# A change to a kernel

A Trainium2 kernel in Tile. Each change is traced through the code before it is run; then its result is given, and at the end why.

## The inputs

From the reference program:

~~~python
kernel_name = 'mk_prb_d2_jaxref_r4_2d12f4'
~~~

The reference program's inputs, by name, type and shape:

~~~text
L0_attn_x: float32 [1, 2048, 512]
L0_attn_Wqkv: float32 [512, 1536]
L0_attn_bqkv: float32 [1536]
L0_attn_Wo: float32 [512, 512]
L0_attn_bo: float32 [512]
L0_ffn_Wg: float32 [2, 512]
L0_ffn_W0a: float32 [1024, 512]
L0_ffn_b0a: float32 [1024]
L0_ffn_W0b: float32 [512, 1024]
L0_ffn_b0b: float32 [512]
L0_ffn_W1a: float32 [1024, 512]
L0_ffn_b1a: float32 [1024]
L0_ffn_W1b: float32 [512, 1024]
L0_ffn_b1b: float32 [512]
L1_attn_log_decay: float32 [16]
L1_attn_Wq: float32 [512, 512]
L1_attn_Wk: float32 [512, 512]
L1_attn_Wv: float32 [512, 512]
L1_attn_Wo: float32 [512, 512]
L1_attn_Wg1: float32 [512, 32]
L1_attn_Wg2: float32 [32, 512]
L1_attn_norm_w: float32 [512]
L1_ffn_w1: float32 [1408, 512]
L1_ffn_w2: float32 [1408, 512]
L1_ffn_w3: float32 [512, 1408]
~~~

## The kernel

This version passes the check below.

~~~python
from contextlib import ExitStack
import concourse.bass as bass
import concourse.tile as tile
from concourse import mybir
from concourse.bass import ds, ts
from concourse.masks import make_identity
from concourse._compat import with_exitstack
F32 = mybir.dt.float32
F32R = mybir.dt.float32r
AF = mybir.ActivationFunctionType
ALU = mybir.AluOpType
AX = mybir.AxisListType
PSUM = bass.MemoryType.PSUM
P = 128
N = 2048
H = 512
KC = H // P
NT = N // P
SB = 512
NSB = N // SB
LB = 256
TPS = SB // P
NH = 16
HD = H // NH
HPG = P // HD
NG = NH // HPG
F0 = 1024
FC0 = F0 // P
F1 = 1408
FC1 = F1 // P
LN_EPS = 1e-5
RMS_EPS = 1e-5
Q_EPS = 1e-8
MASKED = -1e30
SLOPES = [1.0 / 2 ** (k / 2) for k in range(NH)]
@with_exitstack
def block_kernel(
    ctx: ExitStack,
    tc: tile.TileContext,
    x: bass.AP,
    Wqkv: bass.AP,
    bqkv: bass.AP,
    Wo0: bass.AP,
    bo: bass.AP,
    WgT: bass.AP,
    W0aT: bass.AP,
    b0a: bass.AP,
    W0bT: bass.AP,
    b0b: bass.AP,
    W1aT: bass.AP,
    b1a: bass.AP,
    W1bT: bass.AP,
    b1b: bass.AP,
    ld: bass.AP,
    Wq: bass.AP,
    Wk: bass.AP,
    Wv: bass.AP,
    Wo1: bass.AP,
    Wg1: bass.AP,
    Wg2: bass.AP,
    norm_w: bass.AP,
    w1T: bass.AP,
    w2T: bass.AP,
    w3T: bass.AP,
    out: bass.AP,
):
    nc = tc.nc
    ctx.enter_context(nc.allow_non_contiguous_dma(reason="bias and decay vectors laid along partitions"))
    const = ctx.enter_context(tc.tile_pool(name="const", bufs=1))
    resid = ctx.enter_context(tc.tile_pool(name="resid", bufs=1))
    wide = ctx.enter_context(tc.tile_pool(name="wide", bufs=1))
    lnp = ctx.enter_context(tc.tile_pool(name="lnp", bufs=2))
    psa = ctx.enter_context(tc.tile_pool(name="psa", bufs=4, space=PSUM))
    psb = ctx.enter_context(tc.tile_pool(name="psb", bufs=2, space=PSUM))
    psc = ctx.enter_context(tc.tile_pool(name="psc", bufs=2, space=PSUM))
    def ps_a():
        return psa.tile([P, 512], F32, tag="a", name="ps_a")
    def ps_b():
        return psb.tile([P, 512], F32, tag="b", name="ps_b")
    def ps_c():
        return psc.tile([P, 512], F32, tag="c", name="ps_c")
    xr = [resid.tile([P, H], F32, tag=f"x{t}", name=f"x{t}") for t in range(NT)]
    def load_x(tiles):
        for t in tiles:
            nc.sync.dma_start(out=xr[t], in_=x[ts(t, P), :])
    load_x(range(TPS))
    ident = const.tile([P, P], F32, tag="ident", name="ident")
    make_identity(nc, ident)
    neg_half = const.tile([P, NH], F32, tag="neg_half", name="neg_half")
    nc.gpsimd.memset(neg_half, -0.5)
    def columns(ap, n, tag):
        t = const.tile([P, n], F32, tag=tag, name=tag)
        nc.gpsimd.dma_start(out=t, in_=ap.rearrange("(c p) -> p c", p=P))
        return t
    def rows(pool, ap, tag):
        t = pool.tile([P, ap.shape[0]], F32, tag=tag, name=tag)
        nc.gpsimd.dma_start(out=t, in_=ap.partition_broadcast(P))
        return t
    def layernorm_T(t, xT, tl):
        stats = lnp.tile([P, 6], F32, tag="stats", name="stats")
        nc.vector.bn_stats(stats, xr[t])
        mv = lnp.tile([P, 2], F32, tag="mv", name="mv")
        nc.vector.bn_aggr(mv, stats)
        ve = lnp.tile([P, 1], F32, tag="ve", name="ve")
        nc.vector.tensor_scalar(ve, mv[:, 1:2], LN_EPS, None, ALU.add)
        rstd = lnp.tile([P, 1], F32, tag="rstd", name="rstd")
        nc.gpsimd.tensor_tensor(rstd, ve, neg_half[:, 0:1], ALU.pow)
        xn = lnp.tile([P, H], F32, tag="xn", name="xn")
        nc.vector.tensor_scalar(xn, xr[t], mv[:, 0:1], rstd, ALU.subtract, ALU.mult)
        pt = ps_b()
        for c in range(KC):
            nc.tensor.transpose(pt[:, ts(c, P)], xn[:, ts(c, P)], ident)
        nc.scalar.copy(xT[:, :, ts(tl, P)], pt.rearrange("p (c n) -> p c n", c=KC))
    xnT = []
    with tc.tile_pool(name="fw", bufs=1) as fw, tc.tile_pool(name="fh", bufs=1) as fh, tc.tile_pool(
        name="ft", bufs=3
    ) as ft:
        wg = fw.tile([P, KC, 2], F32, tag="wg", name="wg")
        nc.sync.dma_start(out=wg, in_=WgT.rearrange("(c p) e -> p c e", p=P))
        wa, wb = [], []
        for e, (a, b) in enumerate(((W0aT, W0bT), (W1aT, W1bT))):
            at = fw.tile([P, KC, F0], F32, tag=f"wa{e}", name=f"wa{e}")
            for c in range(KC):
                nc.sync.dma_start(out=at[:, c, :], in_=a[ts(c, P), :])
            bt = fw.tile([P, FC0, H], F32, tag=f"wb{e}", name=f"wb{e}")
            for c in range(0, FC0, 2):
                nc.sync.dma_start(
                    out=bt[:, c : c + 2, :], in_=b[ds(c * P, 2 * P), :].rearrange("(c p) h -> p c h", p=P)
                )
            wa.append(at)
            wb.append(bt)
        load_x(range(TPS, NT))
        ba = [columns(b0a, FC0, "b0a"), columns(b1a, FC0, "b1a")]
        bb = [rows(fw, b0b, "b0b"), rows(fw, b1b, "b1b")]
        bo_r = rows(fw, bo, "bo")
        for sb in range(NSB):
            xT = wide.tile([P, KC, SB], F32, tag=f"w{sb}", name=f"xnT{sb}")
            xnT.append(xT)
            masks = []
            for tl in range(TPS):
                t = sb * TPS + tl
                layernorm_T(t, xT, tl)
                nc.gpsimd.tensor_tensor(xr[t], xr[t], bo_r, ALU.add)
                pg = ps_b()
                for c in range(KC):
                    nc.tensor.matmul(
                        pg[:, 0:2], xT[:, c, ts(tl, P)], wg[:, c, :], start=(c == 0), stop=(c == KC - 1)
                    )
                lg = ft.tile([P, 2], F32, tag="lg", name="lg", bufs=2)
                nc.vector.tensor_copy(lg, pg[:, 0:2])
                mk = ft.tile([P, 2], F32, tag=f"mk{tl}", name="mk", bufs=2)
                nc.vector.tensor_tensor(mk[:, 0:1], lg[:, 0:1], lg[:, 1:2], ALU.is_ge)
                nc.vector.tensor_scalar(mk[:, 1:2], mk[:, 0:1], -1.0, 1.0, ALU.mult, ALU.add)
                masks.append(mk)
            for e in range(2):
                hT = fh.tile([P, FC0, SB], F32, tag=f"h{e}", name=f"hT{e}")
                for f in range(FC0):
                    ph = ps_a()
                    for c in range(KC):
                        nc.tensor.matmul(
                            ph, wa[e][:, c, ts(f, P)], xT[:, c, :], start=(c == 0), stop=(c == KC - 1)
                        )
                    if e == 0:
                        nc.scalar.activation(hT[:, f, :], ph, AF.Gelu, bias=ba[0][:, f : f + 1])
                    else:
                        nc.vector.tensor_scalar(hT[:, f, :], ph, ba[1][:, f : f + 1], 0.0, ALU.add, ALU.max)
                for tl in range(TPS):
                    t = sb * TPS + tl
                    po = ps_c()
                    for f in range(FC0):
                        nc.tensor.matmul(
                            po, hT[:, f, ts(tl, P)], wb[e][:, f, :], start=(f == 0), stop=(f == FC0 - 1)
                        )
                    oe = ft.tile([P, H], F32, tag="oe", name="oe")
                    nc.vector.tensor_tensor(oe, po, bb[e], ALU.add)
                    nc.vector.scalar_tensor_tensor(
                        xr[t], oe, masks[tl][:, e : e + 1], xr[t], ALU.mult, ALU.add
                    )
    with tc.tile_pool(name="ac", bufs=1) as ac, tc.tile_pool(name="aw", bufs=2) as aw, tc.tile_pool(
        name="aq", bufs=1
    ) as aq, tc.tile_pool(name="ab", bufs=1) as ab, tc.tile_pool(name="asr", bufs=6) as asr, tc.tile_pool(
        name="apt", bufs=4
    ) as apt, tc.tile_pool(name="asm", bufs=6) as asm:
        bqk = columns(bqkv[0 : 2 * H], 2 * NG, "bqk")
        bv = rows(ac, bqkv[2 * H : 3 * H], "bv")
        scale = float(1.0 / HD**0.5)
        for g in range(NG):
            w3 = aw.tile([P, KC, 3, P], F32, tag="wqkv", name="wqkv", bufs=1)
            for k in range(3):
                nc.sync.dma_start(
                    out=w3[:, :, k, :],
                    in_=Wqkv[:, ds(k * H + g * P, P)].rearrange("(c p) e -> p c e", p=P),
                )
            wo = aw.tile([P, H], F32, tag="wo", name="wo")
            nc.sync.dma_start(out=wo, in_=Wo0[ts(g, P), :])
            qT = aq.tile([P, N], F32, tag="qT", name="qT")
            kT = aq.tile([P, N], F32, tag="kT", name="kT")
            v = aq.tile([P, NT, P], F32, tag="v", name="v")
            for sb in range(NSB):
                pq = ps_a()
                for c in range(KC):
                    nc.tensor.matmul(pq, w3[:, c, 0, :], xnT[sb][:, c, :], start=(c == 0), stop=(c == KC - 1))
                nc.vector.tensor_scalar(qT[:, ts(sb, SB)], pq, bqk[:, g : g + 1], scale, ALU.add, ALU.mult)
                pk = ps_a()
                for c in range(KC):
                    nc.tensor.matmul(pk, w3[:, c, 1, :], xnT[sb][:, c, :], start=(c == 0), stop=(c == KC - 1))
                nc.scalar.activation(kT[:, ts(sb, SB)], pk, AF.Identity, bias=bqk[:, NG + g : NG + g + 1])
                pv = ps_a()
                for tl in range(TPS):
                    for c in range(KC):
                        nc.tensor.matmul(
                            pv[:, ts(tl, P)],
                            xnT[sb][:, c, ts(tl, P)],
                            w3[:, c, 2, :],
                            start=(c == 0),
                            stop=(c == KC - 1),
                        )
                nc.vector.tensor_tensor(
                    v[:, ts(sb, TPS), :],
                    pv.rearrange("p (t e) -> p t e", t=TPS),
                    bv[:, ts(g, P)].unsqueeze(1).to_broadcast([P, TPS, P]),
                    ALU.add,
                )
            bias = []
            for hh in range(HPG):
                bt = ab.tile([P, N], F32, tag=f"bias{hh}", name=f"bias{hh}")
                nc.gpsimd.iota(
                    bt, pattern=[[1, N]], base=P - N, channel_multiplier=-1, allow_small_or_imprecise_dtypes=True
                )
                nc.gpsimd.affine_select(
                    out=bt[:, N - P :],
                    in_=bt[:, N - P :],
                    pattern=[[-1, P]],
                    compare_op=ALU.is_ge,
                    fill=MASKED,
                    base=0,
                    channel_multiplier=1,
                )
                nc.vector.tensor_scalar(bt, bt, SLOPES[g * HPG + hh], None, ALU.mult)
                bias.append(bt)
            def scores(ib, heads):
                nj = ib + 1
                nch = (nj + 3) // 4
                off = N - nj * P
                srow = [asr.tile([P, N], F32, tag="srow", name="srow") for _ in heads]
                mx = [asm.tile([P, 4], F32, tag="mx", name="mx") for _ in heads]
                for ch in range(nch):
                    w = min(512, nj * P - ch * 512)
                    cols = ds(ch * 512, w)
                    pss = []
                    for hh in heads:
                        hp = ds(hh * HD, HD)
                        ps = ps_a()
                        nc.tensor.matmul(ps[:, 0:w], qT[hp, ts(ib, P)], kT[hp, cols], start=True, stop=True)
                        pss.append(ps)
                    for i, hh in enumerate(heads):
                        nc.vector.tensor_tensor_reduce(
                            out=srow[i][:, cols],
                            in0=pss[i][:, 0:w],
                            in1=bias[hh][:, ds(off + ch * 512, w)],
                            scale=1.0,
                            scalar=-3e38,
                            op0=ALU.add,
                            op1=ALU.max,
                            accum_out=mx[i][:, ch : ch + 1],
                        )
                for i in range(len(heads)):
                    nm = asm.tile([P, 1], F32, tag="nm", name="nm")
                    nc.vector.tensor_reduce(nm, mx[i][:, 0:nch], AX.X, ALU.max, negate=True)
                    den = asm.tile([P, 1], F32, tag="den", name="den")
                    row = srow[i][:, 0 : nj * P]
                    nc.scalar.activation(row, row, AF.Exp, bias=nm, accum_out=den)
                    rden = asm.tile([P, 1], F32, tag="rden", name="rden")
                    nc.vector.reciprocal(rden, den)
                    nc.vector.tensor_scalar(row, row, rden, None, ALU.mult)
                return srow
            def values(ib, heads, srow, po):
                nj = ib + 1
                for q4 in range((nj + 3) // 4):
                    nb = min(4, nj - q4 * 4)
                    pTs = []
                    for i in range(len(heads)):
                        pt = ps_b()
                        for k in range(nb):
                            nc.tensor.transpose(pt[:, ts(k, P)], srow[i][:, ts(q4 * 4 + k, P)], ident)
                        pT = apt.tile([P, 512], F32, tag="pT", name="pT")
                        if i == 0:
                            nc.scalar.copy(pT[:, 0 : nb * P], pt[:, 0 : nb * P])
                        else:
                            nc.vector.tensor_copy(pT[:, 0 : nb * P], pt[:, 0 : nb * P])
                        pTs.append(pT)
                    for k in range(nb):
                        jb = q4 * 4 + k
                        for i, hh in enumerate(heads):
                            hp = ds(hh * HD, HD)
                            nc.tensor.matmul(
                                po[hp, 0:P], v[:, jb, hp], pTs[i][:, ts(k, P)], start=(jb == 0), stop=(jb == ib)
                            )
            def project(ib, po):
                aoT = asm.tile([P, P], F32, tag="aoT", name="aoT", bufs=2)
                nc.scalar.copy(aoT, po[:, 0:P])
                py = ps_c()
                nc.tensor.matmul(py, aoT, wo, start=True, stop=True)
                nc.vector.tensor_tensor(xr[ib], py, xr[ib], ALU.add)
            units = [(ib, pair) for ib in range(NT) for pair in range(HPG // 2)]
            ready = scores(0, (0, 1))
            for n, (ib, pair) in enumerate(units):
                now = ready
                if n + 1 < len(units):
                    nib, npair = units[n + 1]
                    ready = scores(nib, (2 * npair, 2 * npair + 1))
                if pair == 0:
                    po = ps_c()
                values(ib, (2 * pair, 2 * pair + 1), now, po)
                if pair == HPG // 2 - 1:
                    project(ib, po)
    wproj = []
    for i, wsrc in enumerate((Wq, Wk, Wv, Wo1)):
        wt = wide.tile([P, KC, H], F32, tag=f"w{i}", name=f"wproj{i}")
        nc.sync.dma_start(out=wt, in_=wsrc.rearrange("(c p) e -> p c e", p=P))
        wproj.append(wt)
    wq, wk, wv, wo = wproj
    wg1 = const.tile([P, KC, HD], F32, tag="wg1", name="wg1")
    nc.sync.dma_start(out=wg1, in_=Wg1.rearrange("(c p) e -> p c e", p=P))
    wg2 = const.tile([HD, H], F32, tag="wg2", name="wg2")
    nc.sync.dma_start(out=wg2, in_=Wg2)
    nw = columns(norm_w, KC, "nw")
    for c in range(KC):
        nc.vector.tensor_scalar(wo[:, c, :], wo[:, c, :], nw[:, c : c + 1], None, ALU.mult)
    w123p = ctx.enter_context(tc.tile_pool(name="w123", bufs=1))
    xn2p = ctx.enter_context(tc.tile_pool(name="xn2", bufs=1))
    ones = const.tile([P, P], F32, tag="ones", name="ones")
    nc.gpsimd.memset(ones, 1.0)
    def quantize(wsrc, m, per, pool, raw, tag):
        n = wsrc.shape[0] // P
        wq = pool.tile([P, n, m], F32R, tag=tag, name=tag)
        parts = [(c, min(per, n - c)) for c in range(0, n, per)]
        sums = raw.tile([P, len(parts)], F32, tag="sums", name="sums")
        def stream(c, k):
            wr = raw.tile([P, per, m], F32, tag="raw", name="raw", bufs=2)
            nc.sync.dma_start(
                out=wr[:, 0:k, :], in_=wsrc[ds(c * P, k * P), :].rearrange("(c p) h -> p c h", p=P)
            )
            return wr
        for i, (c, k) in enumerate(parts):
            wr = stream(c, k)
            nc.vector.tensor_reduce(
                sums[:, i : i + 1],
                wr[:, 0:k, :].rearrange("p c h -> p (c h)"),
                AX.X,
                ALU.add,
                apply_absolute_value=True,
            )
        col = raw.tile([P, 1], F32, tag="col", name="col")
        nc.vector.tensor_reduce(col, sums, AX.X, ALU.add)
        pz = ps_b()
        nc.tensor.matmul(pz[:, 0:1], ones, col, start=True, stop=True)
        cut = raw.tile([P, 2], F32, tag="cut", name="cut")
        nc.vector.tensor_scalar(cut[:, 0:1], pz[:, 0:1], 1.0 / (H * F1), Q_EPS, ALU.mult, ALU.add)
        nc.vector.tensor_scalar(cut[:, 1:2], cut[:, 0:1], -0.5, None, ALU.mult)
        nc.vector.tensor_scalar(cut[:, 0:1], cut[:, 0:1], 0.5, None, ALU.mult)
        for c, k in parts:
            wr = stream(c, k)
            q = wq[:, c : c + k, :]
            nc.vector.tensor_scalar(q, wr[:, 0:k, :], cut[:, 1:2], None, ALU.is_lt)
            nc.vector.scalar_tensor_tensor(q, wr[:, 0:k, :], cut[:, 0:1], q, ALU.is_gt, ALU.subtract)
        return wq
    with tc.tile_pool(name="lc", bufs=1) as lc, tc.tile_pool(name="lq", bufs=1) as lq, tc.tile_pool(
        name="lt", bufs=2
    ) as lt:
        ldr = rows(lc, ld, "ldr")
        ldc = lc.tile([P, NG], F32, tag="ldc", name="ldc")
        ld_hg = ld.rearrange("(g hh) -> hh g", hh=HPG)
        for hh in range(HPG):
            nc.gpsimd.dma_start(out=ldc[ts(hh, HD), :], in_=ld_hg[hh].partition_broadcast(HD))
        diff = lc.tile([P, P], F32, tag="diff", name="diff")
        nc.gpsimd.iota(
            diff, pattern=[[1, P]], base=0, channel_multiplier=-1, allow_small_or_imprecise_dtypes=True
        )
        nc.vector.tensor_scalar(diff, diff, 0.0, None, ALU.max)
        dT = lc.tile([P, HPG, NG, P], F32, tag="dT", name="dT")
        for h in range(NH):
            dst = dT[:, h % HPG, h // HPG, :]
            nc.scalar.activation(dst, diff, AF.Exp, scale=ldr[:, h : h + 1])
            nc.gpsimd.affine_select(
                out=dst, in_=dst, pattern=[[1, P]], compare_op=ALU.is_ge, fill=0.0, base=0, channel_multiplier=-1
            )
        cp1 = lc.tile([P, P], F32, tag="cp1", name="cp1")
        nc.gpsimd.iota(
            cp1, pattern=[[1, P]], base=1, channel_multiplier=0, allow_small_or_imprecise_dtypes=True
        )
        qdec = lc.tile([P, NG, P], F32, tag="qdec", name="qdec")
        for g in range(NG):
            nc.scalar.activation(qdec[:, g, :], cp1, AF.Exp, scale=ldc[:, g : g + 1])
        rest = lc.tile([P, 1], F32, tag="rest", name="rest")
        nc.gpsimd.iota(
            rest, pattern=[[1, 1]], base=P - 1, channel_multiplier=-1, allow_small_or_imprecise_dtypes=True
        )
        kdec = lc.tile([P, NH], F32, tag="kdec", name="kdec")
        nc.scalar.activation(kdec, ldr, AF.Exp, scale=rest)
        cdec = lc.tile([P, NG], F32, tag="cdec", name="cdec")
        nc.scalar.activation(cdec, ldc, AF.Exp, scale=float(P))
        own = lc.tile([P, P], F32, tag="own", name="own")
        nc.gpsimd.memset(own, 0.0)
        for hh in range(HPG):
            nc.gpsimd.memset(own[ts(hh, HD), ts(hh, HD)], 1.0)
        rms_eps = lc.tile([P, 1], F32, tag="rms_eps", name="rms_eps")
        nc.gpsimd.memset(rms_eps, RMS_EPS)
        S = lc.tile([P, NG, P], F32, tag="S", name="S")
        nc.gpsimd.memset(S, 0.0)
        xn2T = []
        for lb in range(N // LB):
            sb, base = lb * LB // SB, lb * LB % SB
            if base == 0:
                xn2T.append(xn2p.tile([P, KC, SB], F32, tag=f"xn2{sb}", name=f"xn2T{sb}"))
            xT = xn2T[sb][:, :, ds(base, LB)]
            for tl in range(LB // P):
                layernorm_T(lb * LB // P + tl, xT, tl)
            if lb == 2:
                w1 = quantize(w1T, F1, 1, w123p, lc, "w1")
            qT = lq.tile([P, NG, LB], F32, tag="qT", name="qT")
            kT = lq.tile([P, NG, LB], F32, tag="kT", name="kT")
            for dst, w in ((qT, wq), (kT, wk)):
                for g in range(NG):
                    pp = ps_a()
                    for c in range(KC):
                        nc.tensor.matmul(
                            pp[:, 0:LB], w[:, c, ts(g, P)], xT[:, c, :], start=(c == 0), stop=(c == KC - 1)
                        )
                    nc.scalar.activation(dst[:, g, :], pp[:, 0:LB], AF.Silu)
            v = lq.tile([P, LB // P, H], F32, tag="v", name="v")
            for tl in range(LB // P):
                pp = ps_a()
                for c in range(KC):
                    nc.tensor.matmul(pp, xT[:, c, ts(tl, P)], wv[:, c, :], start=(c == 0), stop=(c == KC - 1))
                nc.scalar.activation(v[:, tl, :], pp, AF.Silu)
            pg1 = ps_a()
            for c in range(KC):
                nc.tensor.matmul(pg1[0:HD, 0:LB], wg1[:, c, :], xT[:, c, :], start=(c == 0), stop=(c == KC - 1))
            g1T = lq.tile([HD, LB], F32, tag="g1T", name="g1T")
            nc.vector.tensor_copy(g1T, pg1[0:HD, 0:LB])
            sg = lq.tile([P, NG, LB], F32, tag="sg", name="sg")
            for g in range(NG):
                pp = ps_a()
                nc.tensor.matmul(pp[:, 0:LB], wg2[:, ts(g, P)], g1T, start=True, stop=True)
                nc.scalar.activation(sg[:, g, :], pp[:, 0:LB], AF.Sigmoid)
            for tl in range(LB // P):
                t = lb * LB // P + tl
                tok = ts(tl, P)
                qd = lt.tile([P, NG, P], F32, tag="qd", name="qd")
                nc.gpsimd.tensor_tensor(qd, qT[:, :, tok], qdec, ALU.mult)
                pk = ps_b()
                for g in range(NG):
                    nc.tensor.transpose(pk[:, ts(g, P)], kT[:, g, tok], ident)
                kd = lt.tile([P, H], F32, tag="kd", name="kd")
                nc.vector.tensor_tensor(
                    kd.rearrange("p (h d) -> p h d", h=NH),
                    pk.rearrange("p (h d) -> p h d", h=NH),
                    kdec.unsqueeze(2).to_broadcast([P, NH, HD]),
                    ALU.mult,
                )
                pss = [ps_a() for _ in range(HPG)]
                for g in range(NG):
                    for hh in range(HPG):
                        hp = ds(hh * HD, HD)
                        nc.tensor.matmul(
                            pss[hh][:, ts(g, P)], kT[hp, g, tok], qT[hp, g, tok], start=True, stop=True
                        )
                sT = []
                for hh in range(HPG):
                    st = lt.tile([P, NG, P], F32, tag=f"sT{hh}", name=f"sT{hh}", bufs=1)
                    nc.vector.tensor_tensor(
                        st, pss[hh].rearrange("p (g c) -> p g c", g=NG), dT[:, hh, :, :], ALU.mult
                    )
                    sT.append(st)
                po = ps_c()
                for g in range(NG):
                    nc.tensor.matmul(po[:, ts(g, P)], S[:, g, :], qd[:, g, :], start=True, stop=False)
                    for hh in range(HPG):
                        nc.tensor.matmul(
                            po[ts(hh, HD), ts(g, P)],
                            v[:, tl, ds(g * P + hh * HD, HD)],
                            sT[hh][:, g, :],
                            start=False,
                            stop=True,
                        )
                if t < NT - 1:
                    pkv = ps_b()
                    for g in range(NG):
                        nc.tensor.matmul(
                            pkv[:, ts(g, P)], kd[:, ts(g, P)], v[:, tl, ts(g, P)], start=True, stop=True
                        )
                    kv = lt.tile([P, NG, P], F32, tag="kv", name="kv")
                    nc.vector.tensor_tensor(
                        kv,
                        pkv.rearrange("p (g e) -> p g e", g=NG),
                        own.unsqueeze(1).to_broadcast([P, NG, P]),
                        ALU.mult,
                    )
                    for g in range(NG):
                        nc.vector.scalar_tensor_tensor(
                            S[:, g, :], S[:, g, :], cdec[:, g : g + 1], kv[:, g, :], ALU.mult, ALU.add
                        )
                og = lt.tile([P, NG, P], F32, tag="og", name="og")
                nc.vector.tensor_tensor(og, po.rearrange("p (g c) -> p g c", g=NG), sg[:, :, tok], ALU.mult)
                sq = lt.tile([P, H], F32, tag="sq", name="sq", bufs=1)
                ogf = og.rearrange("p g c -> p (g c)")
                nc.gpsimd.tensor_tensor(sq, ogf, ogf, ALU.mult)
                pm = ps_b()
                nc.tensor.matmul(pm, own, sq, start=True, stop=True)
                rms = lt.tile([P, H], F32, tag="rms", name="rms", bufs=1)
                nc.scalar.activation(rms, pm, AF.Sqrt, bias=rms_eps, scale=1.0 / HD)
                nc.vector.reciprocal(rms, rms)
                onT = lt.tile([P, NG, P], F32, tag="onT", name="onT")
                nc.vector.tensor_tensor(onT.rearrange("p g c -> p (g c)"), ogf, rms, ALU.mult)
                py = ps_c()
                for c in range(KC):
                    nc.tensor.matmul(py, onT[:, c, :], wo[:, c, :], start=(c == 0), stop=(c == KC - 1))
                nc.vector.tensor_tensor(xr[t], py, xr[t], ALU.add)
    with tc.tile_pool(name="bc", bufs=1) as bc, tc.tile_pool(name="bh", bufs=1) as bh, tc.tile_pool(
        name="bt", bufs=2
    ) as btp:
        w2 = quantize(w2T, F1, 1, bc, btp, "w2")
        w3 = quantize(w3T, H, 3, bc, btp, "w3")
        for sb in range(NSB):
            xs = [
                wide.tile([P, KC, SB], F32R, tag=f"w{2 * (sb % 2) + i}", name=f"xs{i}{sb}") for i in range(2)
            ]
            nc.gpsimd.tensor_copy(xs[0], xn2T[sb])
            nc.vector.tensor_tensor(xs[1], xn2T[sb], xs[0], ALU.subtract)
            py = [ps_c(), ps_c(), ps_b(), ps_b()]
            def outputs(f, hid):
                for tl in range(TPS):
                    for i in range(2):
                        nc.tensor.matmul(
                            py[tl],
                            hid[i][:, ts(tl, P)],
                            w3[:, f, :],
                            start=(f == 0 and i == 0),
                            stop=(f == FC1 - 1 and i == 1),
                        )
            before = None
            for f in range(FC1):
                p1 = ps_a()
                p2 = ps_a()
                for pp, w in ((p1, w1), (p2, w2)):
                    for c in range(KC):
                        for i in range(2):
                            nc.tensor.matmul(
                                pp,
                                w[:, c, ts(f, P)],
                                xs[i][:, c, :],
                                start=(c == 0 and i == 0),
                                stop=(c == KC - 1 and i == 1),
                            )
                s1 = btp.tile([P, SB], F32, tag="s1", name="s1")
                nc.scalar.activation(s1, p1, AF.Sigmoid)
                hf = btp.tile([P, SB], F32, tag="hf", name="hf")
                nc.vector.tensor_tensor(hf, p2, s1, ALU.mult)
                hid = [bh.tile([P, SB], F32R, tag=f"hid{i}", name=f"hid{i}", bufs=3) for i in range(2)]
                nc.scalar.copy(hid[0], hf)
                nc.vector.tensor_tensor(hid[1], hf, hid[0], ALU.subtract)
                if before is not None:
                    outputs(f - 1, before)
                before = hid
            outputs(FC1 - 1, before)
            for tl in range(TPS):
                t = sb * TPS + tl
                yo = btp.tile([P, H], F32, tag="yo", name="yo")
                nc.vector.tensor_tensor(yo, py[tl], xr[t], ALU.add)
                nc.sync.dma_start(out=out[ts(t, P), :], in_=yo)
_INS = [
    ("L0_attn_x", False),
    ("L0_attn_Wqkv", False),
    ("L0_attn_bqkv", False),
    ("L0_attn_Wo", False),
    ("L0_attn_bo", False),
    ("L0_ffn_Wg", True),
    ("L0_ffn_W0a", True),
    ("L0_ffn_b0a", False),
    ("L0_ffn_W0b", True),
    ("L0_ffn_b0b", False),
    ("L0_ffn_W1a", True),
    ("L0_ffn_b1a", False),
    ("L0_ffn_W1b", True),
    ("L0_ffn_b1b", False),
    ("L1_attn_log_decay", False),
    ("L1_attn_Wq", False),
    ("L1_attn_Wk", False),
    ("L1_attn_Wv", False),
    ("L1_attn_Wo", False),
    ("L1_attn_Wg1", False),
    ("L1_attn_Wg2", False),
    ("L1_attn_norm_w", False),
    ("L1_ffn_w1", True),
    ("L1_ffn_w2", True),
    ("L1_ffn_w3", True),
]
def kernel(**inputs):
    import numpy as _np
    import concourse.bacc as _bacc
    import concourse.tile as _tile
    from concourse import mybir as _mybir
    from concourse.bass_utils import run_bass_kernel_spmd as _run
    nc = _bacc.Bacc("TRN2", target_bir_lowering=False, num_devices=1)
    arrays, args = {}, []
    for name, transposed in _INS:
        a = _np.asarray(inputs[name])
        if name == "L0_attn_x":
            a = a.reshape(N, H)
        a = _np.ascontiguousarray(a.T if transposed else a)
        arrays[f"in_{name}_dram"] = a
        args.append(nc.dram_tensor(f"in_{name}_dram", a.shape, _mybir.dt.from_np(a.dtype), kind="ExternalInput").ap())
    args.append(nc.dram_tensor("out_0_dram", (N, H), F32, kind="ExternalOutput").ap())
    with _tile.TileContext(nc) as tc:
        block_kernel(tc, *args)
    r = _run(nc, [arrays], core_ids=[0])
    return r.results[0]["out_0_dram"].reshape(1, N, H)
~~~

## The check

Each version is built for the chip and then run in the instruction-level simulator with its race detector on. The run must end, and the outputs must be finite and agree with the reference within bounds. A version can fail by a data race, a semaphore race, a deadlock, NaN or inf, wrong values, a read of memory that it has not written, or a refusal by the build. The simulator fills memory that was never written with NaN and refuses most reads of bytes that still belong to an earlier tile. Tile gives a tile its slot at its first write; tiles of one tag take their slots in the order in which the code first writes them, while other ready work may be reordered; a deadlock over slots is found when the kernel is built. The race detector takes semaphore waits and drains, with what follows from them, as order. Queue order serves between TensorE's matmuls and transposes, except in the row-tile case below; on another engine it does not order a compute instruction's write after an earlier compute instruction's read, whatever the distance. It also counts as data races, when nothing orders them, two engines on one PSUM bank and 32-partition quadrant, reads included; two matmuls from different row tiles of one tiling mode into one bank and quadrant; and two Pool instructions in which different Q7 cores both read or both write the same 16 partitions, the cores being counted from each operand's start partition. A wait on an engine's compute instruction covers its earlier compute instructions. Most reads of SBUF or PSUM bytes last written under another tensor's name are refused, padding included.

## Change 1, to the kernel above

~~~diff
--- before.py
+++ after.py
@@ -176,35 +176,135 @@
                     nc.vector.scalar_tensor_tensor(
                         xr[t], oe, masks[tl][:, e : e + 1], xr[t], ALU.mult, ALU.add
                     )
-    with tc.tile_pool(name="ac", bufs=1) as ac, tc.tile_pool(name="aw", bufs=2) as aw, tc.tile_pool(
-        name="aq", bufs=1
-    ) as aq, tc.tile_pool(name="ab", bufs=1) as ab, tc.tile_pool(name="asr", bufs=6) as asr, tc.tile_pool(
-        name="apt", bufs=4
-    ) as apt, tc.tile_pool(name="asm", bufs=6) as asm:
+    with tc.tile_pool(name="ac", bufs=1) as ac, tc.tile_pool(name="aw", bufs=1) as aw, tc.tile_pool(
+        name="ast", bufs=1
+    ) as ast, tc.tile_pool(name="apt", bufs=8) as apt, tc.tile_pool(name="asm", bufs=2) as asm:
         bqk = columns(bqkv[0 : 2 * H], 2 * NG, "bqk")
         bv = rows(ac, bqkv[2 * H : 3 * H], "bv")
         scale = float(1.0 / HD**0.5)
-        for g in range(NG):
-            w3 = aw.tile([P, KC, 3, P], F32, tag="wqkv", name="wqkv", bufs=1)
+        TW = SB + P
+        dist = ac.tile([P, TW], F32, tag="dist", name="dist")
+        nc.gpsimd.iota(
+            dist, pattern=[[1, TW]], base=0, channel_multiplier=-1, allow_small_or_imprecise_dtypes=True
+        )
+        nc.gpsimd.affine_select(
+            out=dist[:, SB:],
+            in_=dist[:, SB:],
+            pattern=[[-1, P]],
+            compare_op=ALU.is_ge,
+            fill=MASKED,
+            base=0,
+            channel_multiplier=1,
+        )
+        miss = ac.tile([P, TPS, 4], F32, tag="miss", name="miss")
+        nc.gpsimd.iota(
+            miss[:, :, 0:3],
+            pattern=[[0, TPS], [SB, 3]],
+            base=-3 * SB - SB // 2,
+            channel_multiplier=1,
+            allow_small_or_imprecise_dtypes=True,
+        )
+        nc.gpsimd.iota(
+            miss[:, :, 3:4],
+            pattern=[[P, TPS], [0, 1]],
+            base=-SB - SB // 2,
+            channel_multiplier=1,
+            allow_small_or_imprecise_dtypes=True,
+        )
+        kpos = ac.tile([P, NT], F32, tag="kpos", name="kpos")
+        nc.gpsimd.iota(
+            kpos,
+            pattern=[[P, NT]],
+            base=-12 * P - SB // 2,
+            channel_multiplier=1,
+            allow_small_or_imprecise_dtypes=True,
+        )
+        kbias = ac.tile([P, NH, NT], F32, tag="kbias", name="kbias")
+        for h in range(NH):
+            nc.vector.tensor_scalar(kbias[:, h, :], kpos, SLOPES[h], None, ALU.mult)
+        pick32 = asm.tile([P, HPG, P], F32, tag="junk", name="pick32", bufs=1)
+        nc.gpsimd.memset(pick32, 0.0)
+        for base in (0, -HPG):
+            nc.gpsimd.affine_select(
+                out=pick32,
+                in_=pick32,
+                pattern=[[-1, HPG], [0, P]],
+                compare_op=ALU.not_equal,
+                fill=1.0,
+                base=base,
+                channel_multiplier=1,
+            )
+        pick = ac.tile([P, HPG, P], F32R, tag="pick", name="pick")
+        nc.vector.tensor_copy(pick, pick32)
+        later32 = asm.tile([P, P], F32, tag="junk", name="later32", bufs=1)
+        nc.gpsimd.memset(later32, 0.0)
+        nc.gpsimd.affine_select(
+            out=later32,
+            in_=later32,
+            pattern=[[1, P]],
+            compare_op=ALU.is_ge,
+            fill=MASKED,
+            base=0,
+            channel_multiplier=-1,
+        )
+        later = ac.tile([P, P], F32R, tag="later", name="later")
+        nc.vector.tensor_copy(later, later32)
+        ident_r = ac.tile([P, P], F32R, tag="ident_r", name="ident_r")
+        nc.vector.tensor_copy(ident_r, ident)
+        mq = ac.tile([P, TPS, P], F32, tag="mq", name="mq")
+        nc.gpsimd.memset(mq, 0.0)
+        group = {}
+        unit = {}
+        def open_group(g):
+            w3 = aw.tile([P, KC, 3, P], F32, tag="wqkv", name="wqkv")
             for k in range(3):
                 nc.sync.dma_start(
                     out=w3[:, :, k, :],
                     in_=Wqkv[:, ds(k * H + g * P, P)].rearrange("(c p) e -> p c e", p=P),
                 )
             wo = aw.tile([P, H], F32, tag="wo", name="wo")
-            nc.sync.dma_start(out=wo, in_=Wo0[ts(g, P), :])
-            qT = aq.tile([P, N], F32, tag="qT", name="qT")
-            kT = aq.tile([P, N], F32, tag="kT", name="kT")
-            v = aq.tile([P, NT, P], F32, tag="v", name="v")
-            for sb in range(NSB):
-                pq = ps_a()
-                for c in range(KC):
-                    nc.tensor.matmul(pq, w3[:, c, 0, :], xnT[sb][:, c, :], start=(c == 0), stop=(c == KC - 1))
-                nc.vector.tensor_scalar(qT[:, ts(sb, SB)], pq, bqk[:, g : g + 1], scale, ALU.add, ALU.mult)
-                pk = ps_a()
-                for c in range(KC):
-                    nc.tensor.matmul(pk, w3[:, c, 1, :], xnT[sb][:, c, :], start=(c == 0), stop=(c == KC - 1))
-                nc.scalar.activation(kT[:, ts(sb, SB)], pk, AF.Identity, bias=bqk[:, NG + g : NG + g + 1])
+            for k, hh in enumerate((0, 2, 1, 3)):
+                nc.sync.dma_start(out=wo[ts(k, HD), :], in_=Wo0[ds(g * P + hh * HD, HD), :])
+            bias, gone = [], ac.tile([P, HPG, TPS, 4], F32, tag="gone", name="gone", bufs=2)
+            for hh in range(HPG):
+                slope = SLOPES[g * HPG + hh] / scale
+                bt = ac.tile([P, TW], F32, tag=f"bias{hh}", name=f"bias{hh}")
+                nc.vector.tensor_scalar(bt, dist, slope, None, ALU.mult)
+                nc.vector.tensor_scalar(gone[:, hh], miss, slope, None, ALU.mult)
+                bias.append(bt)
+            group[g] = {"w3": w3, "wo": wo, "bias": bias, "gone": gone, "K": {}, "v": {}}
+        def project(g, sb):
+            gr = group[g]
+            w3 = gr["w3"]
+            def stack(k, pp):
+                b = bqk[:, k * NG + g : k * NG + g + 1]
+                hi = ast.tile([P, SB], F32R, tag=f"hi{k}", name=f"hi{k}")
+                nc.scalar.activation(hi, pp, AF.Identity, bias=b)
+                lo = ast.tile([P, SB], F32R, tag=f"lo{k}", name=f"lo{k}")
+                nc.vector.scalar_tensor_tensor(lo, pp, b, hi, ALU.add, ALU.subtract)
+                st = ast.tile(
+                    [P, HPG, SB], F32R, tag=f"st{k}", name=("Qs", "Ks")[k], bufs=(2, 5)[k]
+                )
+                for r, half in enumerate(((hi, hi, lo, lo), (hi, lo, hi, lo))[k]):
+                    for hh in range(HPG):
+                        nc.sync.dma_start(
+                            out=st[ts(r, HD), hh, :].bitcast(F32), in_=half[ts(hh, HD), :].bitcast(F32)
+                        )
+                return st
+            def qk(k):
+                def step():
+                    pp = ps_a()
+                    for c in range(KC):
+                        nc.tensor.matmul(
+                            pp, w3[:, c, k, :], xnT[sb][:, c, :], start=(c == 0), stop=(c == KC - 1)
+                        )
+                    st = stack(k, pp)
+                    if k == 0:
+                        unit[g, sb] = {"Q": st}
+                    else:
+                        gr["K"][sb] = st
+                return step
+            def values():
                 pv = ps_a()
                 for tl in range(TPS):
                     for c in range(KC):
@@ -215,105 +315,168 @@
                             start=(c == 0),
                             stop=(c == KC - 1),
                         )
-                nc.vector.tensor_tensor(
-                    v[:, ts(sb, TPS), :],
-                    pv.rearrange("p (t e) -> p t e", t=TPS),
-                    bv[:, ts(g, P)].unsqueeze(1).to_broadcast([P, TPS, P]),
-                    ALU.add,
-                )
-            bias = []
-            for hh in range(HPG):
-                bt = ab.tile([P, N], F32, tag=f"bias{hh}", name=f"bias{hh}")
-                nc.gpsimd.iota(
-                    bt, pattern=[[1, N]], base=P - N, channel_multiplier=-1, allow_small_or_imprecise_dtypes=True
-                )
-                nc.gpsimd.affine_select(
-                    out=bt[:, N - P :],
-                    in_=bt[:, N - P :],
-                    pattern=[[-1, P]],
-                    compare_op=ALU.is_ge,
-                    fill=MASKED,
-                    base=0,
-                    channel_multiplier=1,
-                )
-                nc.vector.tensor_scalar(bt, bt, SLOPES[g * HPG + hh], None, ALU.mult)
-                bias.append(bt)
-            def scores(ib, heads):
-                nj = ib + 1
-                nch = (nj + 3) // 4
-                off = N - nj * P
-                srow = [asr.tile([P, N], F32, tag="srow", name="srow") for _ in heads]
-                mx = [asm.tile([P, 4], F32, tag="mx", name="mx") for _ in heads]
-                for ch in range(nch):
-                    w = min(512, nj * P - ch * 512)
-                    cols = ds(ch * 512, w)
-                    pss = []
-                    for hh in heads:
-                        hp = ds(hh * HD, HD)
-                        ps = ps_a()
-                        nc.tensor.matmul(ps[:, 0:w], qT[hp, ts(ib, P)], kT[hp, cols], start=True, stop=True)
-                        pss.append(ps)
-                    for i, hh in enumerate(heads):
-                        nc.vector.tensor_tensor_reduce(
-                            out=srow[i][:, cols],
-                            in0=pss[i][:, 0:w],
-                            in1=bias[hh][:, ds(off + ch * 512, w)],
-                            scale=1.0,
-                            scalar=-3e38,
-                            op0=ALU.add,
-                            op1=ALU.max,
-                            accum_out=mx[i][:, ch : ch + 1],
-                        )
-                for i in range(len(heads)):
-                    nm = asm.tile([P, 1], F32, tag="nm", name="nm")
-                    nc.vector.tensor_reduce(nm, mx[i][:, 0:nch], AX.X, ALU.max, negate=True)
-                    den = asm.tile([P, 1], F32, tag="den", name="den")
-                    row = srow[i][:, 0 : nj * P]
-                    nc.scalar.activation(row, row, AF.Exp, bias=nm, accum_out=den)
-                    rden = asm.tile([P, 1], F32, tag="rden", name="rden")
-                    nc.vector.reciprocal(rden, den)
-                    nc.vector.tensor_scalar(row, row, rden, None, ALU.mult)
-                return srow
-            def values(ib, heads, srow, po):
-                nj = ib + 1
-                for q4 in range((nj + 3) // 4):
-                    nb = min(4, nj - q4 * 4)
-                    pTs = []
-                    for i in range(len(heads)):
-                        pt = ps_b()
-                        for k in range(nb):
-                            nc.tensor.transpose(pt[:, ts(k, P)], srow[i][:, ts(q4 * 4 + k, P)], ident)
-                        pT = apt.tile([P, 512], F32, tag="pT", name="pT")
-                        if i == 0:
-                            nc.scalar.copy(pT[:, 0 : nb * P], pt[:, 0 : nb * P])
-                        else:
-                            nc.vector.tensor_copy(pT[:, 0 : nb * P], pt[:, 0 : nb * P])
-                        pTs.append(pT)
-                    for k in range(nb):
-                        jb = q4 * 4 + k
-                        for i, hh in enumerate(heads):
-                            hp = ds(hh * HD, HD)
-                            nc.tensor.matmul(
-                                po[hp, 0:P], v[:, jb, hp], pTs[i][:, ts(k, P)], start=(jb == 0), stop=(jb == ib)
-                            )
-            def project(ib, po):
-                aoT = asm.tile([P, P], F32, tag="aoT", name="aoT", bufs=2)
-                nc.scalar.copy(aoT, po[:, 0:P])
-                py = ps_c()
-                nc.tensor.matmul(py, aoT, wo, start=True, stop=True)
-                nc.vector.tensor_tensor(xr[ib], py, xr[ib], ALU.add)
-            units = [(ib, pair) for ib in range(NT) for pair in range(HPG // 2)]
-            ready = scores(0, (0, 1))
-            for n, (ib, pair) in enumerate(units):
-                now = ready
-                if n + 1 < len(units):
-                    nib, npair = units[n + 1]
-                    ready = scores(nib, (2 * npair, 2 * npair + 1))
-                if pair == 0:
-                    po = ps_c()
-                values(ib, (2 * pair, 2 * pair + 1), now, po)
-                if pair == HPG // 2 - 1:
-                    project(ib, po)
+                v = ast.tile([P, TPS, 2, 3, HD], F32, tag="v", name="v", bufs=5)
+                nc.gpsimd.memset(v[:, :, :, 1, :], 1.0)
+                for half in range(2):
+                    nc.vector.tensor_tensor(
+                        v[:, :, :, 2 * half, :],
+                        pv.rearrange("p (t h d) -> p t h d", t=TPS, h=HPG)[:, :, 2 * half : 2 * half + 2, :],
+                        bv[:, ds(g * P + half * 2 * HD, 2 * HD)]
+                        .rearrange("p (h d) -> p h d", h=2)
+                        .unsqueeze(1)
+                        .to_broadcast([P, TPS, 2, HD]),
+                        ALU.add,
+                    )
+                gr["v"][sb] = v
+            return [qk(1), qk(0), values]
+        def maxima(g, sb):
+            un, gr = unit[g, sb], group[g]
+            mx = asm.tile([P, HPG, TPS, 4], F32, tag="mx", name="mx")
+            def one(hh, il, ch):
+                def step():
+                    w = SB if ch < sb else (il + 1) * P
+                    off = 0 if ch < sb else TW - w
+                    ps = ps_a()
+                    nc.tensor.matmul(
+                        ps[:, 0:w], un["Q"][:, hh, ts(il, P)], gr["K"][ch][:, hh, 0:w], start=True, stop=True
+                    )
+                    junk = asm.tile([P, SB], F32, tag="junk", name="junk", bufs=1)
+                    c = 3 - sb + ch
+                    nc.vector.tensor_tensor_reduce(
+                        out=junk[:, 0:w],
+                        in0=ps[:, 0:w],
+                        in1=gr["bias"][hh][:, ds(off, w)],
+                        scale=1.0,
+                        scalar=-3e38,
+                        op0=ALU.add,
+                        op1=ALU.max,
+                        accum_out=mx[:, hh, il, c : c + 1],
+                    )
+                return step
+            def close():
+                lo = 3 - sb
+                nc.vector.tensor_tensor(mx[:, :, :, lo:], mx[:, :, :, lo:], gr["gone"][:, :, :, lo:], ALU.add)
+                nm = asm.tile([P, HPG, TPS], F32, tag="nm", name="nm")
+                nc.vector.tensor_reduce(nm, mx[:, :, :, lo:], AX.X, ALU.max, negate=True)
+                nh = asm.tile([P, HPG, TPS], F32R, tag="nh", name="nh")
+                nc.vector.tensor_copy(nh, nm)
+                for half in range(2):
+                    dst = mq[:, :, half * HPG : (half + 1) * HPG].rearrange("p t h -> p h t")
+                    if half == 0:
+                        nc.vector.tensor_copy(dst, nh)
+                    else:
+                        nc.vector.tensor_tensor(dst, nm, nh, ALU.subtract)
+                pm = ps_a()
+                for il in range(TPS):
+                    nc.tensor.transpose(pm[:, ts(il, P)], mq[:, il, :], ident)
+                mr = asm.tile([P, SB], F32R, tag="mr", name="mr")
+                nc.scalar.copy(mr, pm)
+                un["mr"] = mr
+            steps = [one(hh, il, ch) for ch in range(sb + 1) for hh in range(HPG) for il in range(TPS)]
+            return steps + [close]
+        def attend(g, sb):
+            un, gr = unit[g, sb], group[g]
+            nj = TPS * (sb + 1)
+            pT = {}
+            po = []
+            def expo(jb, hh):
+                def step():
+                    r = max(0, jb - TPS * sb)
+                    cols = ds(r * P, SB - r * P)
+                    ps = ps_b()
+                    nc.tensor.matmul(
+                        ps[:, cols],
+                        gr["K"][jb // TPS][:, hh, ts(jb % TPS, P)],
+                        un["Q"][:, hh, cols],
+                        start=True,
+                        stop=False,
+                    )
+                    if jb >= TPS * sb:
+                        nc.tensor.matmul(ps[:, ts(r, P)], ident_r, later, start=False, stop=False)
+                    nc.tensor.matmul(ps[:, cols], pick[:, hh, :], un["mr"][:, cols], start=False, stop=True)
+                    pt = apt.tile([P, SB], F32, tag="pT", name="pT")
+                    rel = jb - TPS * sb + 12
+                    nc.scalar.activation(
+                        pt[:, cols],
+                        ps[:, cols],
+                        AF.Exp,
+                        bias=kbias[:, g * HPG + hh, rel : rel + 1],
+                        scale=scale,
+                    )
+                    pT[jb, hh] = pt
+                return step
+            def weigh(jb):
+                def step():
+                    if jb == 0:
+                        po.extend([ps_c(), ps_c()])
+                    r = max(0, jb - TPS * sb)
+                    cols = ds(r * P, SB - r * P)
+                    v = gr["v"][jb // TPS][:, jb % TPS].rearrange("p b k d -> p (b k d)")
+                    for hh, at in enumerate((0, 3 * HD, HD, 4 * HD)):
+                        nc.tensor.matmul(
+                            po[hh // 2][ds(64 * (hh % 2), 64), cols],
+                            v[:, ds(at, 2 * HD)],
+                            pT.pop((jb, hh))[:, cols],
+                            start=(jb == 0),
+                            stop=(jb == nj - 1),
+                        )
+                return step
+            def norm():
+                den = asm.tile([P, SB], F32, tag="den", name="den", bufs=1)
+                rows_of = ((0, 0, HD), (1, HD, 0), (0, 2 * HD, 3 * HD), (1, 3 * HD, 2 * HD))
+                for bank, at, sums in rows_of:
+                    nc.scalar.copy(den[ds(at, HD), :], po[bank][ds(sums, HD), :])
+                nc.vector.reciprocal(den, den)
+                aoT = asm.tile([P, SB], F32, tag="aoT", name="aoT", bufs=1)
+                for bank, at, _ in rows_of:
+                    nc.vector.tensor_tensor(
+                        aoT[ds(at, HD), :], po[bank][ds(at, HD), :], den[ds(at, HD), :], ALU.mult
+                    )
+                un["aoT"] = aoT
+            def out_proj(il):
+                def step():
+                    t = sb * TPS + il
+                    py = ps_a()
+                    nc.tensor.matmul(py, un["aoT"][:, ts(il, P)], gr["wo"], start=True, stop=True)
+                    nc.vector.tensor_tensor(xr[t], py, xr[t], ALU.add)
+                return step
+            steps = []
+            for jb in range(nj):
+                steps += [expo(jb, hh) for hh in range(HPG)]
+                if jb:
+                    steps.append(weigh(jb - 1))
+            steps += [weigh(nj - 1), norm]
+            return steps, [out_proj(il) for il in range(TPS)]
+        units = [(g, sb) for g in range(NG) for sb in range(NSB)]
+        def prepare(n):
+            g, sb = units[n]
+            if sb == 0:
+                open_group(g)
+            for s in project(g, sb):
+                yield s
+            for s in maxima(g, sb):
+                yield s
+        for s in prepare(0):
+            s()
+        late = []
+        for n, (g, sb) in enumerate(units):
+            steps, tail = attend(g, sb)
+            other = prepare(n + 1) if n + 1 < len(units) else iter(())
+            n_other = 3 + 16 * (units[n + 1][1] + 1) + 1 if n + 1 < len(units) else 0
+            todo = late
+            done = 0
+            for i, s in enumerate(steps):
+                s()
+                if i >= 4 and todo:
+                    todo.pop(0)()
+                while done < n_other * (i + 1) // len(steps):
+                    next(other)()
+                    done += 1
+            for s in other:
+                s()
+            late = todo + tail
+        for s in late:
+            s()
     wproj = []
     for i, wsrc in enumerate((Wq, Wk, Wv, Wo1)):
         wt = wide.tile([P, KC, H], F32, tag=f"w{i}", name=f"wproj{i}")
~~~

### Trace

1. Hunks in order.
   - Pools: `aq`, `ab`, `asr` go and `ast` comes; `aw` drops to bufs=1 and `apt` rises to 8.
   - Constants added: `dist`, `miss`, `kpos`, `kbias`, `pick`, `later`, `ident_r`, `mq`.
   - `open_group` loads `w3`, `wo`, the bias tiles and `gone`.
   - `project` builds F32R stacks `st0` (2 slots) and `st1` (5), and `v` (5).
   - `maxima` computes row maxima. `attend` does transposed scores, exp, weighted sums, normalisation and output projection.
   - A driver interleaves unit n with the preparation of unit n+1. PSUM tags stay at 4+2+2 banks.

2. Space, in bytes per partition.
   - const 3776, resid 32768, wide 32768, lnp 4352: 73664.
   - ac: bv 2048, dist 2560, miss and kpos 128, kbias 1024, pick 2048, later and ident_r 1024, mq 2048, gone 512, bias 10240: 21632.
   - aw: 6144+2048 = 8192.
   - ast: hi/lo 8192, st0 16384, st1 40960, v 15360: 80896.
   - apt 16384. asm: junk 2048, mx 512, nm and nh 256, mr 4096, den and aoT 4096: 11008.
   - Total 211776. 224 KiB less the 16 KiB descriptor scratch is about 212,800, so about 1,000 bytes remain. It fits, narrowly.

3. Are the stacked products complete? Q rows are `(hi, hi, lo, lo)` and K rows `(hi, lo, hi, lo)`, so the K=128 contraction sums all four products. `st[ts(r, HD), hh, :]` fills rows 0-31 through 96-127 for all four heads, so no byte is unwritten. Both DMA sides are bitcast to F32, so no cast is asked of the SP queue. Whether a builder check wants a rounding producer for an F32R operand is not printed; the values in `hi` and `lo` were already written as F32R.

4. Does the maximum match the exponent?
   - For `ch < sb`, `dist` gives col-p and `miss` gives 512(c-3)-256+p with c-3 = ch-sb. The sum is key minus block start minus 256.
   - For `ch == sb`, off = 640-128(il+1), so dist is 512-128il+col-p; `miss` adds 128il-768+p. The sum is col-256, the same form.
   - `kbias` uses 128(rel-12)+p-256 with rel-12 = jb-4sb, again the same. Query terms are constant in a row and cancel in softmax. `slope/scale` times the later `scale` restores the slope. The exponent is at most about zero, with no overflow.

5. Masks. The diagonal tail of `dist` keeps p >= j. `later` keeps query >= key and puts -1e30 elsewhere, and `ident_r` as lhsT copies it onto `ts(r, P)`. `pick` is 1 at p=hh and p=hh+4, where the transposed `mq` holds the high and low parts. Other columns of `mq` are zero from the memset. For sb=0, `lo`=3 and only column 3 of `mx` is read; it is written at ch=0. No unwritten maximum is read.

6. Value layout. `v` flattens to [h0, 1, h2, h1, 1, h3]. Offsets 0, 96, 32, 128 give: bank 0 rows 0-31 h0, 32-63 its sum, 64-95 h1, 96-127 its sum; bank 1 rows 0-31 sum2, 32-63 h2, 64-95 sum3, 96-127 h3. `rows_of` agrees, and produces order h0, h2, h1, h3, which equals the load order `(0, 2, 1, 3)` of `wo`.

7. PSUM accumulation. At jb=0 r is 0 always, so `start` covers all 512 columns; the two starts in one bank touch different quadrants (0-1 and 2-3), and the Trainium skill says `first_mm` clears only the bank over the quadrants written. Later jb's add on the same or narrower columns. Columns 0-383 never see `stop` on their last add; the Trainium skill says `last_mm` has no observable effect on hardware. In `expo` one start covers `cols`, then two adds stay inside it. All the new matmuls contract over 128 partitions, so no two row tiles meet.

8. Slots for K, v, Q and pT. During attend(g,3), K holds 4 blocks and (g+1,0) takes the fifth. (g+1,1) is written during attend(g+1,0), after every reader of (g,0). The same goes for `v`. Q alternates between two. pT peaks at 8: four for jb-1, four for jb, then `weigh(jb-1)` frees four before the next `expo`. `po` takes both psc banks at `weigh(0)`, after the preceding `norm`; `out_proj` uses psa, so no psc cycle arises.

9. Is `wo` with one slot a deadlock? `open_group(g+1)` runs in attend(g,3), before out_proj(g,3) reads `wo` of g; that read comes in attend(g+1,0). So the new DMA must await a reader written later in the code. out_proj(g,3) needs `aoT`, from K, Q, v and mr of (g,3), all made earlier. No step before it reads the new `wo`; its first reader is out_proj(g+1,0). If the SP queue were fixed in code order, the stack DMAs behind `wo` would block maxima(g+1,0) and then TensorE. But the slot is given at the first write, and other ready work passes a write without a slot, so the stack DMAs go ahead. The dependency graph has no cycle: old reader, release, new write, new reader.

10. Other single slots. The bias tiles of g are last read by maxima(g,3), finished in the code before attend(g,3). `w3` is last read by project(g,3). `gone` has two. `aoT` of unit n is read at steps 4 to 7 of the next unit, before its `norm` at step 20 or later. `junk` passes pick32, later32 and scratch, each written before it is read. Nothing there waits in a ring.

11. Driver. `n_other` is 3+16(sb+1)+1, equal to three project steps plus `maxima`. `unit[g, sb]` is set when the `qk(0)` step runs, before `maxima` is called by the generator. The final loop over `late` runs the last projections.

12. Operand rules. `nc.scalar.copy` moves 32 partitions between quadrant starts; `tensor_tensor` into `aoT` has one PSUM input. Pool work touches only SBUF and starts at partition 0. Matmul pairs are both F32R or both F32. DVE patterns have at most three free dims.

13. Weighing. No race, value or coverage fault was found. The riskiest access is the single-slot `wo` written ahead of its old reader; that closes because no step before `out_proj` reads the new `wo`, and other ready work passes a write without a slot. Residual risk: a builder check on the bitcast F32R stacks, the roughly 1,000 spare bytes, and the `wo` ordering. The forecast is a pass.

Verdict before the run: it passes the check (chance of passing: 69 in 100).

### Result

The version passed the check.

## Why change 1 passed

A near version produced NaN or inf:

~~~text
NonfiniteError: dt.float32@ps_b_1603_set:[[512, 128], [1, 512]]_acted has 771 nonfinite elements, 1.17645263671875%
~~~

From that version to this one:

~~~diff
--- before.py
+++ after.py
@@ -223,5 +223,5 @@
         for h in range(NH):
             nc.vector.tensor_scalar(kbias[:, h, :], kpos, SLOPES[h], None, ALU.mult)
-        pick32 = ac.tile([P, HPG, P], F32, tag="pick32", name="pick32")
+        pick32 = asm.tile([P, HPG, P], F32, tag="junk", name="pick32", bufs=1)
         nc.gpsimd.memset(pick32, 0.0)
         for base in (0, -HPG):
@@ -237,4 +237,19 @@
         pick = ac.tile([P, HPG, P], F32R, tag="pick", name="pick")
         nc.vector.tensor_copy(pick, pick32)
+        later32 = asm.tile([P, P], F32, tag="junk", name="later32", bufs=1)
+        nc.gpsimd.memset(later32, 0.0)
+        nc.gpsimd.affine_select(
+            out=later32,
+            in_=later32,
+            pattern=[[1, P]],
+            compare_op=ALU.is_ge,
+            fill=MASKED,
+            base=0,
+            channel_multiplier=-1,
+        )
+        later = ac.tile([P, P], F32R, tag="later", name="later")
+        nc.vector.tensor_copy(later, later32)
+        ident_r = ac.tile([P, P], F32R, tag="ident_r", name="ident_r")
+        nc.vector.tensor_copy(ident_r, ident)
         mq = ac.tile([P, TPS, P], F32, tag="mq", name="mq")
         nc.gpsimd.memset(mq, 0.0)
@@ -377,4 +392,6 @@
                         stop=False,
                     )
+                    if jb >= TPS * sb:
+                        nc.tensor.matmul(ps[:, ts(r, P)], ident_r, later, start=False, stop=False)
                     nc.tensor.matmul(ps[:, cols], pick[:, hh, :], un["mr"][:, cols], start=False, stop=True)
                     pt = apt.tile([P, SB], F32, tag="pT", name="pT")
@@ -387,14 +404,4 @@
                         scale=scale,
                     )
-                    if jb >= TPS * sb:
-                        nc.gpsimd.affine_select(
-                            out=pt[:, ts(r, P)],
-                            in_=pt[:, ts(r, P)],
-                            pattern=[[1, P]],
-                            compare_op=ALU.is_ge,
-                            fill=0.0,
-                            base=0,
-                            channel_multiplier=-1,
-                        )
                     pT[jb, hh] = pt
                 return step
~~~

The easiest place to break was `Exp` on the diagonal blocks. `mr` holds the negated maximum over allowed keys only, so a future key in the block keeps a positive bias of slope times (key minus query), up to 127 for head 0, whose slope is 1. Float32 `Exp` overflows above about 88.7.

`nc.tensor.matmul(ps[:, ts(r, P)], ident_r, later, start=False, stop=False)` adds -1e30 to those entries in PSUM before the activation, so they become 0.

The near version ran `Exp` first and masked `pt` afterwards with `affine_select` and `fill=0.0`. Its message reports 771 of 65536 elements. With slope 1 and bias alone, distances 89 to 127 give 39·40/2 = 780 entries, close to 771; query-key scores shift the edge. The tile is likely the `Exp` of a full-width head 0 block; the message does not name the instruction.

The deciding rule comes from the code's arithmetic plus the message: an intermediate inf in an activation's result, here that of `Exp`, fails even if later overwritten. That fill would have removed the inf; its effect on a chip was not run.

The trace in hindsight. Step 5 holds the deciding line, `later`, but treats it only as a mask. Step 4's sentence "The exponent is at most about zero, with no overflow" is true of this version, but its argument covers allowed keys only: without `later`, future keys in head 0 would reach about +127. Step 13 therefore ranks `wo` as riskiest and does not name the overflow that `later` prevents. The space sum of 211776 with about 1,000 spare, the value layout, slots and counts recount correctly. The pass settles the doubts over the F32R bitcasts, the spare bytes and the `wo` order; step 3 rested on builder behaviour not printed.

To carry over. When an attention change takes the row maximum over allowed keys only, check that masked scores are lowered before `Exp`, and bound the exponent for masked entries with the largest slope and distance. Where that exponent exceeds about 88.7, zeroing after `Exp` leaves an inf on the way.
